# A change to a kernel

A Trainium2 kernel in raw Bass. Each change is traced through the code before it is run; then its result is given, and at the end why.

## The inputs

From the reference program:

~~~python
kernel_name = 'mk_xattn_seq_d4_seqx_r8_8b941d'
~~~

The reference program's inputs, by name, type and shape:

~~~text
x: float32 [8, 256, 256]
ctx_1024: float32 [8, 1601, 128]
pos_1xS: int32 [1, 256]
mask_BxS_ik0: int32 [8, 256]
mask_BxS2_bk0: bool [8, 1601]
L0_xattn_ln_in_w: float32 [256]
L0_xattn_ln_post_attn_w: float32 [256]
L0_xattn_ln_post_cross_w: float32 [256]
L0_xattn_v_qkv: float32 [256, 768]
L0_xattn_l_qkv: float32 [256, 768]
L0_xattn_v_dense: float32 [256, 256]
L0_xattn_l_dense: float32 [256, 256]
L0_xattn_cq_w: float32 [256, 128]
L0_xattn_ckv_w: float32 [128, 256]
L0_xattn_cdense_w: float32 [128, 256]
L0_xattn_v_gate: float32 [256, 688]
L0_xattn_v_up: float32 [256, 688]
L0_xattn_v_down: float32 [688, 256]
L0_xattn_l_gate: float32 [256, 688]
L0_xattn_l_up: float32 [256, 688]
L0_xattn_l_down: float32 [688, 256]
L1_xattn_ln_q_g: float32 [256]
L1_xattn_ln_q_b: float32 [256]
L1_xattn_Wq: float32 [256, 1024]
L1_xattn_Wkv: float32 [128, 2048]
L1_xattn_Wo: float32 [1024, 256]
L1_xattn_attn_gate: float32 [1]
L1_xattn_ln_ff_g: float32 [256]
L1_xattn_ln_ff_b: float32 [256]
L1_xattn_W1: float32 [256, 1024]
L1_xattn_W2: float32 [1024, 256]
L1_xattn_ff_gate: float32 [1]
L2_xattn_W_mem: float32 [256, 128]
L2_xattn_W_gate: float32 [256, 512]
L2_xattn_b_gate: float32 [256]
L2_xattn_norm_w: float32 [256]
L3_xattn_W_mem: float32 [256, 128]
L3_xattn_W_gate: float32 [256, 512]
L3_xattn_b_gate: float32 [256]
L3_xattn_norm_w: float32 [256]
~~~

## The kernel

This version passes the check below. Parts that the changes do not touch are left out, as marked.

~~~python
import numpy as np
import concourse.bass as bass
from concourse import mybir
from contextlib import ExitStack
F32, F32R, BF16 = mybir.dt.float32, mybir.dt.float32r, mybir.dt.bfloat16
I32, U8 = mybir.dt.int32, mybir.dt.uint8
ACT, ALU, AX = mybir.ActivationFunctionType, mybir.AluOpType, mybir.AxisListType
P = 128
B, S, D = 8, 256, 256
DC = D // P
C = 128
NK = 1601
KT = -(-NK // P)
KLAST = NK - (KT - 1) * P
NKP = NK + NK % 2
# ... lines 16 to 18 left out
NH = 16
SHD, CHD, XHD = D // NH, C // NH, 64
FF0, FF1 = 688, 1024
NG = NH // 4
NP = NH // 2
BIG = 1e30
EXP_LN = "natural_log_exp_and_others"
class Phase:
# ... lines 27 to 35 left out
    def sem(self, name):
        self.sems.append(self.nc.alloc_semaphore(f"{self.name}_{name}"))
        return self.sems[-1]
    def sems2(self, name):
        return [self.sem(f"{name}{k}") for k in range(2)]
    def sb(self, name, shape, dt=F32):
        return self.stack.enter_context(self.nc.sbuf_tensor(f"{self.name}_{name}", shape, dt))
# ... lines 43 to 55 left out
def first(b):
    return isinstance(b, int) and b == 0
def half(b, p):
    return b // 2 if isinstance(b, int) else (b - p) // 2
class Chain:
    def __init__(self, eng, sem, before):
        self.eng, self.sem, self.n = eng, sem, before
# ... lines 63 to 132 left out
def self_projections(nc, src, c, qk_d, v_d):
    with Phase(nc, "selfproj") as ph:
# ... lines 135 to 144 left out
        qk = ph.sb("qk", [P, 2, 4, S])
        qk_split = ph.sb("qk_split", [P, 2, 2, 4, S], F32R)
        v = ph.sb("v", [P, 2, 2, NH, 32])
        var_ps, qk_ps, rot_ps, v_ps = (ph.banks(n, k) for n, k in (("var", 1), ("qk", 2), ("rot", 2), ("v", 2)))
        x_ready, q_stored, v_stored = ph.sems2("x_ready"), ph.sems2("q_stored"), ph.sems2("v_stored")
# ... lines 150 to 152 left out
        qk_ready, raw_ready, rot_ready, turned = (ph.sem(n) for n in ("qk_ready", "raw_ready", "rot_ready", "turned"))
        rot_used, hi_ready, lo_ready = ph.sem("rot_used"), ph.sem("hi_ready"), ph.sem("lo_ready")
        v_ready, v_copied, v_set, out_free = (ph.sem(n) for n in ("v_ready", "v_copied", "v_set", "out_free"))
        with nc.Block() as block:
# ... lines 157 to 165 left out
            def _(pool):
                nc.gpsimd.memset(v[:], 0.0).then_inc(v_set, 1)
                pool.wait_ge(v_set, 1)
                nc.gpsimd.memset(v[:, :, :, :, SHD:SHD + 1], 1.0).then_inc(v_set, 1)
                pool.sem_inc(out_free, 2)
                with pool.Fori(0, B // 2) as i:
                    for p in range(2):
                        b = i * 2 + p
                        pool.wait_ge(hi_ready, b + 1)
                        nc.gpsimd.tensor_tensor(qk_split[:, p, 1], qk[:, p], qk_split[:, p, 0], ALU.subtract).then_inc(lo_ready, 1)
                        pool.wait_ge(lo_ready, b + 1)
                        for r in range(4):
                            pool.dma_start(qk_d[b, :, :, :, r], qk_split[32 * r:32 * r + 32, p].bitcast(F32)).then_inc(q_stored[p], 16)
                        pool.wait_ge(v_copied, b * 2 + 2 + PRIME)
                        pool.dma_start(v_d[b], v[:, p]).then_inc(v_stored[p], 16)
# ... lines 181 to 184 left out
            def _(act):
                act.preload_act_table_set(EXP_LN)
                prime(act, raw_ready, v_copied, ln_ready)
                def ahead(b, p):
                    act.wait_ge(x_ready[p], half(b, p) * 16 + 16)
                    act.wait_ge(var_ready, b + PRIME)
                    nc.scalar.activation(sq[:], x[:, p], ACT.Square).then_inc(sq_ready, 1)
                    act.wait_ge(var_ready, b + 1 + PRIME)
                    nc.scalar.activation(ln[:], var_ps[0][:, 0:S], ACT.Ln, bias=c["eps6"][:, 0:1]).then_inc(ln_ready, 1)
                    act.wait_ge(ln_ready, b + 1 + PRIME)
                    nc.scalar.activation(rs[:, p], ln[:], ACT.Exp, scale=-0.5).then_inc(rs_ready, 1)
                def main(b, p):
                    for m in range(4):
                        act.wait_ge(qk_ready, b * 4 + m + 1)
                        act.wait_ge(turned, b * 4 + m - 1 + PRIME)
                        nc.scalar.activation(raw[:, m % 2], qk_ps[m % 2][:, 0:S], ACT.Copy).then_inc(raw_ready, 1)
                    act.wait_ge(out_free, b + 1)
                    act.wait_ge(v_set, 2)
                    for t in range(2):
                        act.wait_ge(v_ready, b * 2 + t + 1 + PRIME)
# ... lines 205 to 212 stand in the diff
                dve.sem_inc(x_free, 2)
                prime(dve, turned, rot_used)
                def ahead(b, p):
# ... lines 216 to 227 left out
                def main(b, p):
                    dve.wait_ge(out_free, b + 1)
                    for m in range(4):
                        ch = m % 2
                        dve.wait_ge(raw_ready, b * 4 + m + 1 + PRIME)
                        nc.vector.tensor_tensor(by_cos[:, ch], raw[:, ch], c["cos"][:], ALU.mult)
                        dve.wait_ge(rot_ready, b * 4 + m + 1)
                        nc.vector.tensor_tensor(by_sin[:, ch], rot_ps[ch][:, 0:S], c["sin"][:], ALU.mult).then_inc(
# ... lines 236 to 241 stand in the diff
                prime(pe, v_ready, var_ready)
                def ahead(b, p):
                    pe.wait_ge(sq_ready, b + 1)
                    pe.wait_ge(ln_ready, b + PRIME)
                    for k in range(DC):
                        last = nc.tensor.matmul(var_ps[0][:, 0:S], c["mean"][:], sq[:, k], start=(k == 0), stop=(k == DC - 1))
                    last.then_inc(var_ready, 1)
# ... lines 249 to 275 left out
PRIME = 4
# ... lines 277 to 279 left out
def counted(eng, sem, n):
    if isinstance(n, int) and n <= 0:
        return
    eng.wait_ge(sem, n + PRIME)
def units(eng, per, ahead, step):
    ahead((0, 0, 0, 0))
    def batch(b, p, last=False):
        for g in range(per):
            if g + 1 < per:
                step((b, p, g, b * per + g), (b, p, g + 1, b * per + g + 1))
            elif not last:
                step((b, p, g, b * per + g), (b + 1, 1 - p, 0, b * per + per))
            else:
                step((b, p, g, b * per + g), None)
    with eng.Fori(0, B // 2 - 1) as i:
        batch(i * 2, 0)
# ... lines 296 to 301 stand in the diff
        return b, p, g + 1, n + 1
# ... lines 303 to 309 stand in the diff
        p0, p1 = ph.sb("p0", [P, 2, 4, S]), ph.sb("p1", [P, 2, 4, P])
# ... lines 311 to 317 stand in the diff
            ph.sem(n) for n in ("av_ready", "av_copied", "sum_ready", "ln_ready", "rsum_ready", "out_ready"))
        ROWS = (slice(0, 64), slice(64, P))
        TERMS = ((0, 0, 0), (16, 1, 0), (32, 1, 1), (48, 0, 1))
        def two_banks(ps, width):
            return ps[:].rearrange("p (i x) -> p i x", i=2)[:, :, 0:width]
        with nc.Block() as block:
# ... lines 324 to 352 stand in the diff
            def _(pool):
                prime(pool, out_ready)
                def step(u, nxt):
                    b, p, g, n = u
# ... lines 357 to 363 stand in the diff
                prime(act, p0_ready, p1_ready, av_copied, ln_ready, rsum_ready)
                def exponentials(u):
                    b, p, g, n = u
                    act.wait_ge(av_ready, n - 1 + PRIME)
                    act.wait_ge(s0_ready, n + 1 + PRIME)
                    nc.scalar.activation(p0[:, g % 2], s0_ps[:].rearrange("p (k s) -> p k s", k=4), ACT.Exp,
                                         scale=SHD ** -0.5).then_inc(p0_ready, 1)
                    act.wait_ge(s1_ready, n + 1 + PRIME)
                    nc.scalar.activation(p1[:, g % 2].rearrange("p (i k) s -> p i (k s)", i=2), two_banks(s1_ps, 2 * P), ACT.Exp,
                                         scale=SHD ** -0.5).then_inc(p1_ready, 1)
                def step(u, nxt):
                    b, p, g, n = u
                    act.wait_ge(av_ready, n + 1 + PRIME)
                    act.wait_ge(out_ready, n - 1 + PRIME)
                    nc.scalar.activation(av[:, g % 2], av_ps[:, 0:S], ACT.Copy).then_inc(av_copied, 1)
                    if nxt:
                        exponentials(nxt)
                    act.wait_ge(sum_ready, n + 1 + PRIME)
                    nc.scalar.activation(ln_sum[:], sum_ps[:, 0:S], ACT.Ln).then_inc(ln_ready, 1)
# ... lines 383 to 389 stand in the diff
                def maxima(u):
                    b, p, g, n = u
                    dve.wait_ge(diag_ready, n + PRIME)
                    for j in range(4):
                        dve.wait_ge(max_ready, n * 4 + j + 1 + PRIME)
                        nc.vector.tensor_reduce(negmax[:, j % 2 * 2 + j // 2], max_ps[j % 2][:, 0:3 * P].rearrange(
# ... lines 396 to 399 left out
                    dve.wait_ge(s1_ready, n - 1 + PRIME)
# ... lines 401 to 404 left out
                def ahead(u):
                    maxima(u)
                    maxima(following(u, NG))
# ... lines 408 to 427 stand in the diff
                                         start=False, stop=True).then_inc(max_ready, 1)
                def scores(u, t):
                    b, p, g, n = u
                    lo, w = t * P, S - t * P
                    ps = (s0_ps, s1_ps)[t]
                    if t == 0:
                        pe.wait_ge(diag_ready, n + 1 + PRIME)
                        pe.wait_ge(p0_ready, n + PRIME)
                    else:
# ... lines 437 to 444 stand in the diff
                                         start=False, stop=False)
                        last = nc.tensor.matmul(o, c["ones_r"][:], diag[:, g % 2, 2 * i:2 * i + 2, lo:S], start=False, stop=True)
                    last.then_inc(s1_ready if t else s0_ready, 1)
                def values(u, t):
                    b, p, g, n = u
                    if t == 0:
                        if g == 0:
                            pe.wait_ge(v_loaded[p], half(b, p) * 16 + 16)
# ... lines 453 to 467 left out
                def ahead(u):
                    for w in (u, following(u, NG)):
                        maxima(w, 0)
                        maxima(w, 1)
                    scores(u, 0)
                    scores(u, 1)
                def step(u, nxt):
                    after = nxt and following(nxt, NG)
                    if after:
                        maxima(after, 0)
                    values(u, 0)
                    if after:
                        maxima(after, 1)
                    values(u, 1)
                    if nxt:
# ... lines 483 to 489 stand in the diff
        self.loaded, self.stored = ph.sems2("ctx_loaded"), ph.sem("ctx_stored")
        self.mt_ready, self.read, self.steps, self.ready, self.hi_ready, self.lo_ready = (
            ph.sem(n) for n in ("mt_ready", "ctx_read", "ctx_steps", "ctx_ready", "ctx_hi_ready", "ctx_lo_ready"))
# ... lines 493 to 505 left out
    def load(self, sp, b):
        if b >= 2:
            sp.wait_ge(self.read, b - 1)
        sp.dma_start(self.ct[:, b % 2, :], self.src["ctx_t"][b]).then_inc(self.loaded[b % 2], 16)
        sp.dma_start(self.mk_words[:, b % 2, :], self.src["key_mask"][b].partition_broadcast(P)).then_inc(self.loaded[b % 2], 16)
    def store(self, sp, b):
        sp.wait_ge(self.lo_ready, b + 1)
        sp.dma_start(self.masked_d[b], self.split[:].bitcast(F32)).then_inc(self.stored, 16)
    def scalar_step(self, act, b):
        act.wait_ge(self.ready, b + 1)
        if b:
            act.wait_ge(self.stored, 16 * b)
        self.nc.scalar.activation(self.split[:, 0], self.out[:], ACT.Copy).then_inc(self.hi_ready, 1)
    def pool_step(self, pool, b):
        pool.wait_ge(self.hi_ready, b + 1)
        self.nc.gpsimd.tensor_tensor(self.split[:, 1], self.out[:], self.split[:, 0], ALU.subtract).then_inc(self.lo_ready, 1)
    def finish(self, sp):
        sp.wait_ge(self.stored, 16 * B)
    LINKS = 10
    def vector_step(self, dve, b, i):
# ... lines 526 to 532 left out
        elif i == 1:
            ch.link(nc.vector.tensor_scalar(valid[:], invalid[:], -1.0, 1.0, ALU.mult, ALU.add))
        elif i == 2:
# ... lines 536 to 539 left out
        elif i == 3:
            ch.link(nc.vector.scalar_tensor_tensor(kept[:], valid[:], stat[:, 2:3], self.ct[:, p, :], ALU.max, ALU.mult))
            dve.sem_inc(self.read, 1)
        elif i == 4:
# ... lines 544 to 557 left out
def residual_norm(nc, c, name, x_d, norm, w_norm, b_norm=None, attn_d=None, w_attn=None, experts=False, gate=None,
                  x_out_d=None, normed_d=None, w_proj=None, proj_d=None, split=False, scale_q=None):
    NE = 2 if experts else 1
    with Phase(nc, name) as ph:
# ... lines 562 to 576 left out
        loaded, at_loaded, w_ready = ph.sems2("loaded"), ph.sems2("at_loaded"), ph.sem("w_ready")
        stored, pr_stored = ph.sems2("stored"), ph.sems2("pr_stored")
# ... lines 579 to 586 left out
        pair = min(kp, 2)
        with nc.Block() as block:
            @block.sync
            def _(sp):
                prime(sp, *stored, *pr_stored)
# ... lines 592 to 609 left out
                def load(u):
                    load_attn(u)
                    load_x(u)
                    load_attn(following(u, 1))
                def step(u, nxt):
# ... lines 615 to 619 left out
                    if x_out_d is not None:
                        sp.wait_ge(x1_ready, b + 1 + PRIME)
                        sp.dma_start(x_out_d[b], x1[:, p]).then_inc(stored[p], 16)
                    if normed_d is not None:
                        sp.wait_ge(xn_ready, b + 1 + PRIME)
                        sp.dma_start(normed_d[b], xn[:, p]).then_inc(stored[p], 16)
# ... lines 626 to 628 left out
                units(sp, 1, load, step)
                for p in range(2):
                    if n_stored:
                        sp.wait_ge(stored[p], B // 2 * n_stored * 16 + PRIME)
# ... lines 633 to 635 left out
            def _(act):
# ... lines 637 to 640 left out
                def ahead(u):
                    b, p, _, _ = u
                    act.wait_ge(xc_ready, b + 1 + PRIME)
                    act.wait_ge(var_ready, b + PRIME)
                    nc.scalar.activation(sq[:], xc[:], ACT.Square).then_inc(sq_ready, 1)
# ... lines 646 to 653 left out
                def project(u):
# ... lines 655 to 657 left out
                    act.wait_ge(pr_stored[p], half(b, p) * 16 + PRIME)
                    for m in range(kpp):
                        act.wait_ge(pr_ready, b * kpp + m + 1 + PRIME)
                        src = pr_ps[m % 4][:, 0:pair * S].rearrange("p (m s) -> p m s", m=pair)
# ... lines 662 to 666 left out
                        else:
                            nc.scalar.activation(pr[:, p, pair * m:pair * m + pair], src, ACT.Copy).then_inc(pr_copied, 1)
# ... lines 669 to 671 left out
                def step(u, nxt):
                    if nxt:
                        ahead(nxt)
                    project(u)
                    if nxt:
                        statistics(nxt)
                units(act, 1, first_unit, step)
            @block.vector
            def _(dve):
# ... lines 681 to 683 left out
                def split_experts(u):
                    b, p, _, _ = u
                    dve.wait_ge(at_loaded[p], half(b, p) * 16 + 16)
# ... lines 687 to 692 left out
                def residual(u):
                    b, p, _, _ = u
                    dve.wait_ge(loaded[p], half(b, p) * 16 + 16)
                    if n_stored:
                        dve.wait_ge(stored[p], half(b, p) * 16 * n_stored + PRIME)
# ... lines 698 to 716 left out
                def normalise(u):
# ... lines 718 to 721 left out
                    dst = xs if norm == "layer" else xn[:, p]
# ... lines 723 to 737 left out
                def low_parts(u):
                    b, p, _, _ = u
                    dve.wait_ge(pr_stored[p], half(b, p) * 16 + PRIME)
# ... lines 741 to 752 left out
                def step(u, nxt):
                    if nxt:
                        residual(nxt)
                    if kp and split:
                        low_parts(u)
                    if nxt:
                        normalise(nxt)
                    if experts and nxt and following(nxt, 1):
                        split_experts(following(nxt, 1))
                units(dve, 1, first_unit, step)
            @block.tensor
            def _(pe):
# ... lines 765 to 767 left out
                def attend(u):
# ... lines 769 to 773 left out
                    else:
                        pe.wait_ge(at_loaded[p], half(b, p) * 16 + 16)
# ... lines 776 to 811 left out
                def step(u, nxt):
                    if nxt:
                        attend(nxt)
                    project(u)
                    if nxt:
                        statistics(nxt)
# ... lines 818 to 820 left out
def cross_attention_0(nc, src, c, q_d, out_d):
    with Phase(nc, "cross0") as ph:
# ... lines 823 to 825 left out
        ks = ph.sb("ks", [P, NG, NKP], F32R)
# ... lines 827 to 834 left out
        loaded, stored, w_ready = ph.sems2("loaded"), ph.sems2("stored"), ph.sem("w_ready")
        ln_ready, q_loaded, v_set, qd_set = ph.sem("ln_ready"), ph.sems2("q_loaded"), ph.sem("v_set"), ph.sem("qd_set")
# ... lines 837 to 843 left out
        ROWS = (slice(0, 64), slice(64, P))
# ... lines 845 to 860 left out
        with nc.Block() as block:
            @block.sync
            def _(sp):
# ... lines 864 to 867 left out
                def load(b, p):
                    counted(sp, probs_used, (b - 1) * NG * KT)
                    sp.dma_start(ct[:, p], src["ctx_t"][b]).then_inc(loaded[p], 16)
                def load_q(u):
# ... lines 872 to 874 left out
                    for j in range(4):
                        r = slice(32 * j, 32 * j + 32)
                        sp.dma_start(qd[r, g, j % 2].bitcast(F32), q_d[b, r, g, :]).then_inc(q_loaded[g % 2], 16)
                def ahead(u):
                    load(0, 0)
                    load_q(u)
                    load_q(following(u, NG))
                def step(u, nxt):
                    b, p, g, n = u
                    if g == 0 and not (isinstance(b, int) and b == B - 1):
                        load(b + 1, 1 - p)
                    after = nxt and following(nxt, NG)
                    if after:
                        load_q(after)
                    sp.wait_ge(out_ready, n + 1 + PRIME)
                    for j in range(4):
                        row = 32 * g + CHD * j
                        sp.dma_start(out_d[b, row:row + CHD, :], out[32 * j:32 * j + CHD, g % 2]).then_inc(stored[g % 2], 16)
                units(sp, NG, ahead, step)
                for s in stored:
                    sp.wait_ge(s, 64 * B * NG // 2 + PRIME)
            @block.gpsimd
            def _(pool):
# ... lines 898 to 913 left out
                def step(u, nxt):
                    b, p, g, n = u
                    if nxt:
                        diagonals(nxt)
                    pool.wait_ge(rsum_ready, n + 1 + PRIME)
                    pool.wait_ge(stored[g % 2], (b * 2 + g // 2) * 64 + PRIME)
                    nc.gpsimd.tensor_tensor(out[:, g % 2], av[:], rsum[:], ALU.mult).then_inc(out_ready, 1)
                units(pool, NG, diagonals, step)
            @block.scalar
            def _(act):
# ... lines 924 to 947 left out
                def exponentials(of_tile, r):
# ... lines 949 to 957 left out
                def copy_av(u):
# ... lines 959 to 961 left out
                    nc.scalar.activation(av[:], av_ps[:, 0:S], ACT.Copy).then_inc(av_copied, 1)
# ... lines 963 to 992 left out
                def ahead(u):
                    for i in range(2):
                        for h in range(2):
                            k_half(u, i, h)
                    for i in range(2):
                        for h in range(2):
                            k_half(following(u, NG), i, h)
                    for i in range(2):
                        values(u, i)
                    for r in range(2):
                        exponentials(tile(u, None, 0), r)
                    beside(u, following(u, NG), 1)
                def step(u, nxt):
                    for t in range(2, KT + 1):
                        beside(u, nxt, t)
                    if nxt:
                        beside(nxt, following(nxt, NG), 1, u)
                    else:
                        log_sum(u)
                        inverse_sum(u)
# ... lines 1013 to 1075 left out
                def step(u, nxt):
                    for t in range(1, KT + 1):
                        beside(u, nxt, t)
# ... lines 1079 to 1231 left out
def v_share(g):
    lo = (0, 4, 7, 10, 13)
    return range(lo[g % 4], lo[g % 4 + 1])
def cross_attention_1(nc, src, c, masked_d, q_d, out_d):
    with Phase(nc, "cross1") as ph:
# ... lines 1237 to 1251 left out
        loaded, q_loaded, stored = ph.sems2("loaded"), ph.sems2("q_loaded"), ph.sems2("stored")
# ... lines 1253 to 1262 left out
        ROWS = (slice(0, 64), slice(64, P))
# ... lines 1264 to 1282 left out
        with nc.Block() as block:
            @block.sync
            def _(sp):
# ... lines 1286 to 1289 left out
                def load(b, p):
                    counted(sp, probs_used, (b - 1) * NP * KT + EARLY - PRIME)
                    sp.dma_start(c_hi[:, p].bitcast(F32), masked_d[b, :, 0]).then_inc(loaded[p], 16)
                    sp.dma_start(c_lo[:, p].bitcast(F32), masked_d[b, :, 1]).then_inc(loaded[p], 16)
# ... lines 1294 to 1297 left out
                def ahead(u):
                    load(0, 0)
                    load_q(u)
                    load_q(following(u, NP))
                def step(u, nxt):
                    b, p, g, n = u
                    after = nxt and following(nxt, NP)
                    if after:
                        load_q(after)
                    if g == 0 and not (isinstance(b, int) and b == B - 1):
                        load(b + 1, 1 - p)
                    sp.wait_ge(out_ready, n + 1 + PRIME)
                    sp.dma_start(out_d[b, :, g, :], out[:, g % 2]).then_inc(stored[g % 2], 16)
# ... lines 1311 to 1314 left out
            def _(pool):
# ... lines 1316 to 1331 left out
                def result(u):
# ... lines 1333 to 1335 left out
                    pool.wait_ge(stored[g % 2], (b * (NP // 2) + g // 2) * 16 + PRIME)
                    nc.gpsimd.tensor_tensor(out[:, g % 2], av[:], rsum[:], ALU.mult).then_inc(out_ready, 1)
                def step(u, nxt):
                    for t in range(4, KT):
                        add(u, t)
                    if nxt:
                        if following(nxt, NP):
                            queries_low(following(nxt, NP))
                        for t in range(1, 4):
                            add(nxt, t)
                    result(u)
                def ahead(u):
                    queries_low(u)
                    queries_low(following(u, NP))
                    for t in range(1, 4):
                        add(u, t)
                units(pool, NP, ahead, step)
            @block.scalar
            def _(act):
# ... lines 1355 to 1357 left out
                for part in range(2):
                    cols = slice(part * NP * P, (part + 1) * NP * P)
                    nc.scalar.activation(w_hi[:, cols], w[:, cols], ACT.Copy).then_inc(w_hi_ready, 1)
                def k_high(u, i):
# ... lines 1362 to 1365 left out
                    nc.scalar.activation(k_hi[:, g % 2, k0:k0 + w], r_ps[K_BANK[i]][:, 0:w], ACT.Copy).then_inc(kh_ready, 1)
                def v_tile(hb, t, bank):
# ... lines 1368 to 1373 left out
                    nc.scalar.activation(v[0:w, h, t], r_ps[bank][0:w, :], ACT.Copy).then_inc(v_ready, 1)
# ... lines 1375 to 1385 left out
                def copy_av(u):
# ... lines 1387 to 1389 left out
                    nc.scalar.activation(av[:], av_ps[:, 0:S], ACT.Copy).then_inc(av_copied, 1)
# ... lines 1391 to 1397 left out
                def ahead(u):
                    second = following(u, NP)
                    for i in range(NC):
                        k_high(u, i)
                    for t in range(KT):
                        v_tile((0, 0, 0), t, t % 3)
                    for i in range(NC):
                        k_high(second, i)
                    for t in SETS[0]:
                        exponential(u, t)
# ... lines 1408 to 1426 left out
                def step(u, nxt):
                    for s in range(1, NS):
                        slot(u, nxt, s)
                    if nxt:
                        slot(nxt, following(nxt, NP), 0)
                    inverse_sum(u)
# ... lines 1433 to 1437 left out
            def _(dve):
# ... lines 1439 to 1443 left out
                def queries(u):
# ... lines 1445 to 1448 left out
                    dve.wait_ge(q_loaded[g % 2], (b * (NP // 2) + g // 2 + 1) * 16)
# ... lines 1450 to 1481 left out
                def ahead(u):
                    second = following(u, NP)
                    queries(u)
                    for i in range(NC):
                        k_low(u, i)
                    for q in range(NM):
                        maxima(u, q)
                    diagonals(u)
                    copy_shift(u)
                    queries(second)
                    for i in range(NC):
                        k_low(second, i)
# ... lines 1494 to 1514 left out
            def _(pe):
                prime(pe, kp_ready, vp_ready, max_ready, shift_ready, s_ready, probs_used, probs_used, sum_ready)
                def k_chunk(u, i):
                    b, p, g, n = u
                    k0, w = KCH[i]
                    if i == 0:
                        pe.wait_ge(loaded[p], half(b, p) * 32 + 32)
# ... lines 1522 to 1526 left out
                def v_tile(hb, t, bank):
                    b, p, h = hb
                    w = width(t)
                    pe.wait_ge(loaded[p], half(b, p) * 32 + 32)
# ... lines 1531 to 1535 left out
                def maxima(u, q):
# ... lines 1537 to 1543 left out
                    nc.tensor.matmul(r_ps[MAX_BANK[q]][:, 0:w], q_hi[ROWS[h], g % 2, t * P:(t + 1) * P],
                                     k_hi[ROWS[h], g % 2, k0:k0 + w], start=True, stop=True).then_inc(max_ready, 1)
# ... lines 1546 to 1641 left out
                def value_item(u, nxt, hb, t, j):
                    if j < 2:
                        pe.wait_ge(maxed, nxt[3] * NM + (6, 15)[j] + PRIME)
                    elif j == 3:
                        pe.wait_ge(shifted, nxt[3] + 1 + PRIME)
                    elif following(nxt, NP):
                        pe.wait_ge(k_ready, (nxt[3] + 1) * NC + 3 + PRIME)
                    v_tile(hb, t, V_BANK[j])
                def key_item(u, after, i):
# ... lines 1651 to 1653 left out
                    elif value_count(u, 1) is not None:
                        pe.wait_ge(v_ready, value_count(u, 1) + PRIME)
                    k_chunk(after, i)
                def slot(u, nxt, s, before):
                    after = nxt and following(nxt, NP)
# ... lines 1659 to 1665 left out
                    elif nxt:
# ... lines 1667 to 1683 left out
                def step(u, nxt):
                    for s in range(1, NS):
                        slot(u, nxt, s, None)
                    if nxt:
                        slot(nxt, following(nxt, NP), 0, u)
                    else:
                        sums(u)
                def start(u):
                    ahead(u)
                    slot(u, following(u, NP), 0, None)
                units(pe, NP, start, step)
def first_layer_tail(nc, src, c, x1_d, cross_d, masked_d, x3_d, q_d):
    kh = -(-FF0 // P)
    NH_ = 2 * kh
    KP = NP // 2
    with Phase(nc, "tail0") as ph:
        wa = ph.sb("wa", [P, D])
        wi = [ph.sb(f"wi{k}", [P, DC, kh * P]) for k in range(4)]
        wo, wq = ph.sb("wo", [P, NH_, D]), ph.sb("wq", [P, DC, NP * P])
# ... lines 1703 to 1709 left out
        pr = ph.sb("pr", [P, NP, S])
        in_ps, out_ps, at_ps, stat_ps, pr_ps = (
            ph.banks("in", 3), ph.banks("out", 1)[0], ph.banks("at", 1)[0], ph.banks("stat", 1)[0], ph.banks("pr", 2))
        VAR_C, VAR_A = slice(0, S), slice(S, 2 * S)
        wa_ready, wi_ready, wo_ready, wq_ready = (ph.sem(n) for n in ("wa_ready", "wi_ready", "wo_ready", "wq_ready"))
        loaded, x_stored, q_stored = ph.sems2("loaded"), ph.sems2("x_stored"), ph.sem("q_stored")
# ... lines 1716 to 1729 left out
        with nc.Block() as block:
            @block.sync
            def _(sp):
                def load(b):
                    wait(sp, x2_ready, b - 1)
                    sp.dma_start(at[:, b % 2], cross_d[b]).then_inc(loaded[b % 2], 16)
                    sp.dma_start(x1[:, b % 2], x1_d[b]).then_inc(loaded[b % 2], 16)
                sp.dma_start(wa[:], src["cdense"][:, 0]).then_inc(wa_ready, 16)
                load(0)
                for k, n in enumerate(("v_gate", "v_up", "l_gate", "l_up")):
                    sp.dma_start(wi[k][:], src[n]).then_inc(wi_ready, 16)
                load(1)
                masked.load_table(sp)
                masked.load(sp, 0)
# ... lines 1744 to 1746 left out
                for j in range(B + 2):
                    if batch(j + 2) is not None:
                        load(j + 2)
                    if batch(j + 1) is not None:
                        masked.load(sp, j + 1)
# ... lines 1752 to 1756 left out
                    if batch(j - 2) is not None:
                        sp.wait_ge(pr_copied, (j - 1) * KP)
# ... lines 1759 to 1782 left out
            def _(act):
# ... lines 1784 to 1800 left out
                def copy_query(b, m):
                    act.wait_ge(pr_ready, b * KP + m + 1)
                    wait(act, q_stored, 16 * b)
                    nc.scalar.activation(pr[:, 2 * m:2 * m + 2], pr_ps[m % 2][:].rearrange("p (m s) -> p m s", m=2), ACT.Copy
                                         ).then_inc(pr_copied, 1)
                inverse_a(0)
                for j in range(B + 2):
                    h, n, q1, q2 = batch(j), batch(j + 1), batch(j - 1), batch(j - 2)
                    for m in range(NH_):
                        if h is not None:
                            hidden(h, m)
# ... lines 1812 to 1824 stand in the diff
                masked.prime_vector(dve)
                def residual_a(b):
                    dve.wait_ge(loaded[b % 2], 32 * (b // 2 + 1))
# ... lines 1828 to 1860 left out
                def query(b):
# ... lines 1862 to 1867 left out
                    wait(dve, pr_ready, (b - 1) * KP)
# ... lines 1869 to 1892 left out
            def _(pe):
# ... lines 1894 to 1942 left out
                def project(b, m):
# ... lines 1944 to 1947 left out
                    wait(pe, pr_copied, b * KP + m - 1)
# ... lines 1949 to 1956 left out
                for j in range(B + 2):
                    h, n, q1, q2 = batch(j), batch(j + 1), batch(j - 1), batch(j - 2)
# ... lines 1959 to 1969 left out
                    if q2 is not None:
                        for m in range(KP):
                            project(q2, m)
                    if h is not None:
                        down(h)
def feed_forward(nc, src, c, name, x_d, normed_d, w_in, w_out, out_d, silu, gate=None, w_proj=None, proj_d=None):
    NE = 2 if silu else 1
    kh = w_out[0].shape[1]
    with Phase(nc, name) as ph:
# ... lines 1979 to 1988 left out
        loaded, stored, pr_stored, w_ready = ph.sems2("loaded"), ph.sems2("stored"), ph.sems2("pr_stored"), ph.sem("w_ready")
        xe_ready, in_ready, act_ready, hid_ready, down_ready, out_ready, pr_ready, pr_copied = (
            ph.sem(n) for n in ("xe_ready", "in_ready", "act_ready", "hid_ready", "down_ready", "out_ready", "pr_ready", "pr_copied"))
        n_loaded = ph.sems2("n_loaded")
        NB_ = NE * kh if silu else kh // 2
        n_weights = len(w_in) + NE + (proj_d is not None)
        with nc.Block() as block:
            @block.sync
            def _(sp):
# ... lines 1998 to 2015 left out
                def load(u):
                    load_normed(u)
                    load_x(u)
                    load_normed(following(u, 1))
                def step(u, nxt):
                    if nxt and following(nxt, 1):
                        load_normed(following(nxt, 1))
                    if nxt:
                        load_x(nxt)
                    b, p, _, _ = u
                    sp.wait_ge(out_ready, b + 1 + PRIME)
                    sp.dma_start(out_d[b], out[:, p]).then_inc(stored[p], 16)
                    if proj_d is not None:
                        sp.wait_ge(pr_copied, b + 1 + PRIME)
                        sp.dma_start(proj_d[b], pr[:, p]).then_inc(pr_stored[p], 16)
                units(sp, 1, load, step)
                for p in range(2):
                    sp.wait_ge(stored[p], B // 2 * 16 + PRIME)
# ... lines 2034 to 2036 left out
            def _(act):
# ... lines 2038 to 2053 left out
                def step(u, nxt):
                    b, p, _, _ = u
                    if nxt:
                        hidden(nxt)
                    if proj_d is not None:
                        act.wait_ge(pr_ready, b + 1 + PRIME)
                        act.wait_ge(pr_stored[p], half(b, p) * 16 + PRIME)
                        nc.scalar.activation(pr[:, p], pr_ps[0][:, 0:S], ACT.Copy).then_inc(pr_copied, 1)
                units(act, 1, hidden, step)
            @block.vector
            def _(dve):
# ... lines 2065 to 2067 left out
                def split(u):
                    b, p, _, _ = u
                    dve.wait_ge(n_loaded[p], half(b, p) * 16 + 16)
# ... lines 2071 to 2084 left out
                def step(u, nxt):
# ... lines 2086 to 2090 left out
                    dve.wait_ge(loaded[p], half(b, p) * 16 + 16)
                    dve.wait_ge(stored[p], half(b, p) * 16 + PRIME)
# ... lines 2093 to 2099 left out
                def ahead(u):
                    if silu:
                        split(u)
                        split(following(u, 1))
                        hidden(u)
                units(dve, 1, ahead, step)
            @block.tensor
            def _(pe):
                prime(pe, in_ready, down_ready, pr_ready)
                pe.wait_ge(w_ready, n_weights * 16)
                def hidden(u):
# ... lines 2111 to 2113 left out
                    else:
                        pe.wait_ge(n_loaded[p], half(b, p) * 16 + 16)
# ... lines 2116 to 2144 left out
def memory_layers(nc, src, c, q_d, x_d, out_d):
# ... lines 2146 to 2151 left out
    with Phase(nc, "mem") as ph:
        ct, cn = ph.sb("ct", [P, 4, NKP]), ph.sb("cn", [P, 4, KT, C])
        ct_r = ph.sb("ct_r", [P, 4, NKP], F32R)
        q2, q2_r = ph.sb("q2", [P, 4, S]), ph.sb("q2_r", [P, 2, S], F32R)
# ... lines 2156 to 2167 left out
        s_ps, max_ps, av_ps = ph.banks("s", 3), ph.banks("max", 2), ph.banks("av", 1)[0]
        g0_ps, g1_ps = ph.banks("g0", 1)[0], ph.banks("g1", 1)[0]
        keys_loaded, values_loaded = ([ph.sem(f"{n}{k}") for k in range(4)] for n in ("keys_loaded", "values_loaded"))
        w_ready, b_ready, stored = ph.sem("w_ready"), ph.sem("b_ready"), ph.sems2("stored")
# ... lines 2172 to 2191 left out
        with nc.Block() as block:
            @block.sync
            def _(sp):
                def load_keys(b):
# ... lines 2196 to 2198 left out
                    sp.dma_start(q2[:, b % 4], q_d[b]).then_inc(keys_loaded[b % 4], 16)
                def load_values(b):
                    if b >= 4:
                        wait(sp, f_ready, AT[2, b - 4] + 1)
                    sp.dma_start(cn[:, b % 4], src["ctx_n"][b]).then_inc(values_loaded[b % 4], 16)
                    sp.dma_start(x5[:, b % 4], x_d[b]).then_inc(values_loaded[b % 4], 16)
# ... lines 2205 to 2212 left out
                def store(b):
                    n = finished(AT[3, b]) - 1
                    sp.wait_ge(out_ready, AT[3, b] + 1)
                    sp.dma_start(out_d[b], out[:, n % 2]).then_inc(stored[n % 2], 16)
# ... lines 2217 to 2268 left out
            def _(act):
                act.preload_act_table_set(EXP_LN)
                act.wait_ge(b_ready, 2)
                def round_keys(j):
# ... lines 2273 to 2278 left out
                    nc.scalar.activation(ct_r[:, b % 4], ct[:, b % 4], ACT.Copy).then_inc(rounded, 1)
# ... lines 2280 to 2289 left out
                def copy_av(j):
                    act.wait_ge(probs_used, (j + 1) * NS)
                    wait(act, mem_ready, j)
                    nc.scalar.activation(av[:], av_ps[:, 0:S], ACT.Copy).then_inc(av_copied, 1)
# ... lines 2294 to 2317 left out
                def copy_query(j):
                    b = ORDER[j][1]
                    act.wait_ge(pr_ready, projected(j))
                    if b >= 4:
                        wait(act, s_ready, (AT[3, b - 4] + 1) * NS)
                    nc.scalar.activation(q3_r[:, b % 4], g1_ps[:, 0:S], ACT.Copy)
                    nc.scalar.activation(q3[:, b % 4], g1_ps[:, 0:S], ACT.Copy).then_inc(pr_copied, 1)
# ... lines 2325 to 2549 left out
def build(nc, src, out):
    def scratch(name, shape, dt=F32):
        return nc.dram_tensor("d_" + name, shape, dt, kind="Internal").ap()
    with ExitStack() as ctx:
# ... lines 2554 to 2574 left out
        qk_d = scratch("self_qk", [B, 2 * SHD, 2, 4, 4, S])
        v_d = scratch("self_v", [B, P, 2, NH, 32])
# ... lines 2577 to 2690 left out
~~~

## The check

Each version is built for the chip and then run in the instruction-level simulator with its race detector on. The run must end, and the outputs must be finite and agree with the reference within bounds. A version can fail by a data race, a semaphore race, a deadlock, NaN or inf, wrong values, a read of memory that it has not written, or a refusal by the build. The simulator fills memory that was never written with NaN and refuses most reads of bytes that still belong to an earlier tile.

## Change 1, to the kernel above

~~~diff
--- before.py
+++ after.py
@@ -205,8 +205,6 @@
                         nc.scalar.activation(v[:, p, t, :, 0:SHD],
                                              v_ps[t][:, 0:D].rearrange("p (h d) -> p h d", h=NH),
                                              ACT.Copy).then_inc(v_copied, 1)
-                    act.wait_ge(turned, b * 4 + 4 + PRIME)
-                    nc.scalar.activation(qk_split[:, p, 0], qk[:, p], ACT.Copy).then_inc(hi_ready, 1)
                 batches(act, ahead, main)
             @block.vector
             def _(dve):
@@ -236,6 +234,8 @@
                             rot_used, 1)
                         dve.wait_ge(rot_used, b * 4 + m + 1 + PRIME)
                         nc.vector.tensor_tensor(qk[:, p, m], by_cos[:, ch], by_sin[:, ch], ALU.add).then_inc(turned, 1)
+                    dve.wait_ge(turned, b * 4 + 4 + PRIME)
+                    nc.vector.tensor_copy(qk_split[:, p, 0], qk[:, p]).then_inc(hi_ready, 1)
                 batches(dve, ahead, main)
             @block.tensor
             def _(pe):
@@ -296,6 +296,12 @@
         batch(i * 2 + 1, 1)
     batch(B - 2, 0)
     batch(B - 1, 1, last=True)
+def each_unit(per, ahead, step):
+    def unit(n):
+        return (n // per, n // per % 2, n % per, n) if n < B * per else None
+    ahead(unit(0))
+    for n in range(B * per):
+        step(unit(n), unit(n + 1))
 def following(u, per):
     b, p, g, n = u
     if g + 1 < per:
@@ -303,7 +309,7 @@
     return None if isinstance(b, int) and b == B - 1 else (b + 1, 1 - p, 0, n + 1)
 def self_attention(nc, c, qk_d, v_d, out_d):
     with Phase(nc, "self") as ph:
-        qs, ks = ph.sb("qs", [P, 2, NP, S], F32R), ph.sb("ks", [P, 2, NP, S], F32R)
+        qs, ks = ph.sb("qs", [P, 3, NP, S], F32R), ph.sb("ks", [P, 3, NP, S], F32R)
         v = ph.sb("v", [P, 2, 2, NH, 32])
         negmax = ph.sb("negmax", [P, 4, 3])
         diag = ph.sb("diag", [P, 2, 4, S], F32R)
@@ -311,7 +317,8 @@
         av, ln_sum, rsum, out = ph.sb("av", [P, 2, S]), ph.sb("ln_sum", [P, S]), ph.sb("rsum", [P, S]), ph.sb("out", [P, 2, S])
         max_ps, s0_ps, s1_ps = ph.banks("max", 2), ph.banks("s0", 1, 1024)[0], ph.banks("s1", 1, 1024)[0]
         av_ps, sum_ps = ph.banks("av", 1)[0], ph.banks("sum", 1)[0]
-        q_loaded, v_loaded, stored = ph.sems2("q_loaded"), ph.sems2("v_loaded"), ph.sems2("stored")
+        first_loaded, q_loaded = [ph.sem(f"first_loaded{k}") for k in range(NG)], [ph.sem(f"q_loaded{k}") for k in range(3)]
+        v_loaded, stored = ph.sems2("v_loaded"), ph.sems2("stored")
         max_ready, maxed, negmax_ready, diag_ready = (ph.sem(n) for n in ("max_ready", "maxed", "negmax_ready", "diag_ready"))
         s0_ready, s1_ready, p0_ready, p1_ready = (ph.sem(n) for n in ("s0_ready", "s1_ready", "p0_ready", "p1_ready"))
         av_ready, av_copied, sum_ready, ln_ready, rsum_ready, out_ready = (
@@ -324,29 +331,38 @@
             @block.sync
             def _(sp):
                 prime(sp, *stored)
-                def load(b, p):
-                    counted(sp, s1_ready, (b - 1) * NG)
+                def load_heads(b, pairs, sem):
                     for i in range(2):
                         for row, q_term, k_term in TERMS:
                             to = slice(64 * i + row, 64 * i + row + SHD)
                             for dst, term, k in ((qs, q_term, 0), (ks, k_term, 1)):
-                                sp.dma_start(dst[to, p].bitcast(F32), qk_d[b, SHD * i:SHD * i + SHD, term, 2 * k:2 * k + 2].rearrange(
-                                    "d m r s -> d (m r) s")).then_inc(q_loaded[p], 16)
+                                sp.dma_start(dst[to, b % 3, pairs].bitcast(F32), qk_d[b, SHD * i:SHD * i + SHD, term, 2 * k:2 * k + 2].rearrange(
+                                    "d m r s -> d (m r) s")[:, pairs]).then_inc(sem, 16)
+                def load_values(b):
                     counted(sp, av_ready, (b - 1) * NG)
-                    sp.dma_start(v[:, p], v_d[b]).then_inc(v_loaded[p], 16)
+                    sp.dma_start(v[:, b % 2], v_d[b]).then_inc(v_loaded[b % 2], 16)
                 def ahead(u):
-                    load(0, 0)
-                    load(1, 1)
+                    for g in range(NG):
+                        load_heads(0, slice(2 * g, 2 * g + 2), first_loaded[g])
+                        if g == 0:
+                            load_values(0)
+                    load_heads(1, slice(0, NP), q_loaded[1])
+                    load_values(1)
+                    load_heads(2, slice(0, NP), q_loaded[2])
                 def step(u, nxt):
                     b, p, g, n = u
-                    if g == NG - 1 and not (isinstance(b, int) and b >= B - 2):
-                        load(b + 2, p)
+                    if g == NG - 1:
+                        if b + 3 < B:
+                            sp.wait_ge(s1_ready, (b + 1) * NG + PRIME)
+                            load_heads(b + 3, slice(0, NP), q_loaded[b % 3])
+                        if b + 2 < B:
+                            load_values(b + 2)
                     sp.wait_ge(out_ready, n + 1 + PRIME)
                     for j in range(4):
                         row = g % 2 * 64 + j * SHD
                         sp.dma_start(out_d[b, row:row + SHD, g // 2, :], out[32 * j:32 * j + SHD, g % 2]
                                      ).then_inc(stored[g % 2], 16)
-                units(sp, NG, ahead, step)
+                each_unit(NG, ahead, step)
                 for s in stored:
                     sp.wait_ge(s, 64 * B * NG // 2 + PRIME)
             @block.gpsimd
@@ -357,7 +373,7 @@
                     pool.wait_ge(rsum_ready, n + 1 + PRIME)
                     pool.wait_ge(stored[g % 2], (b * 2 + g // 2) * 64 + PRIME)
                     nc.gpsimd.tensor_tensor(out[:, g % 2], av[:, g % 2], rsum[:], ALU.mult).then_inc(out_ready, 1)
-                units(pool, NG, lambda u: None, step)
+                each_unit(NG, lambda u: None, step)
             @block.scalar
             def _(act):
                 act.preload_act_table_set(EXP_LN)
@@ -383,7 +399,7 @@
                     act.wait_ge(ln_ready, n + 1 + PRIME)
                     act.wait_ge(out_ready, n + PRIME)
                     nc.scalar.activation(rsum[:], ln_sum[:], ACT.Exp, scale=-1.0).then_inc(rsum_ready, 1)
-                units(act, NG, exponentials, step)
+                each_unit(NG, exponentials, step)
             @block.vector
             def _(dve):
                 prime(dve, maxed, diag_ready)
@@ -408,20 +424,22 @@
                 def step(u, nxt):
                     if nxt and following(nxt, NG):
                         maxima(following(nxt, NG))
-                units(dve, NG, ahead, step)
+                each_unit(NG, ahead, step)
             @block.tensor
             def _(pe):
                 prime(pe, max_ready, s0_ready, s1_ready, av_ready, sum_ready)
                 def maxima(u, jj):
                     b, p, g, n = u
-                    if g == 0 and jj == 0:
-                        pe.wait_ge(q_loaded[p], half(b, p) * 256 + 256)
+                    if b == 0 and jj == 0:
+                        pe.wait_ge(first_loaded[g], 256)
+                    elif g == 0 and jj == 0:
+                        pe.wait_ge(q_loaded[b % 3], 256 * (b // 3 + (b % 3 > 0)))
                     pe.wait_ge(maxed, n * 4 + 2 * jj + PRIME)
                     pair = 2 * g + jj
                     for t in range(2):
                         for i in range(2):
-                            nc.tensor.matmul(max_ps[i][:, t * P:t * P + (t + 1) * P], qs[ROWS[i], p, pair, t * P:(t + 1) * P],
-                                             ks[ROWS[i], p, pair, 0:(t + 1) * P], start=(t == 0), stop=False)
+                            nc.tensor.matmul(max_ps[i][:, t * P:t * P + (t + 1) * P], qs[ROWS[i], b % 3, pair, t * P:(t + 1) * P],
+                                             ks[ROWS[i], b % 3, pair, 0:(t + 1) * P], start=(t == 0), stop=False)
                     for i in range(2):
                         o = max_ps[i][:].rearrange("p (t s) -> p t s", t=2)[:, :, 0:P]
                         nc.tensor.matmul(o, c["ident_b"][:], c["causal"][:, 0, 0:P].unsqueeze(1).to_broadcast([P, 2, P]),
@@ -437,8 +455,8 @@
                         pe.wait_ge(p1_ready, n + PRIME)
                     for jj in range(2):
                         for i in range(2):
-                            nc.tensor.matmul(ps[:, i * 512 + jj * w:i * 512 + (jj + 1) * w], ks[ROWS[i], p, 2 * g + jj, lo:lo + P],
-                                             qs[ROWS[i], p, 2 * g + jj, lo:S], start=(jj == 0), stop=False)
+                            nc.tensor.matmul(ps[:, i * 512 + jj * w:i * 512 + (jj + 1) * w], ks[ROWS[i], b % 3, 2 * g + jj, lo:lo + P],
+                                             qs[ROWS[i], b % 3, 2 * g + jj, lo:S], start=(jj == 0), stop=False)
                     for i in range(2):
                         o = ps[:, i * 512:i * 512 + 2 * w].rearrange("p (j s) -> p j s", j=2)
                         nc.tensor.matmul(o[:, :, 0:P], c["ident_b"][:], c["causal_tb"][:, 0, 0:P].unsqueeze(1).to_broadcast([P, 2, P]),
@@ -483,7 +501,7 @@
                         scores(nxt, 0)
                         scores(nxt, 1)
                     sums(u)
-                units(pe, NG, ahead, step)
+                each_unit(NG, ahead, step)
 class MaskedContext:
     def __init__(self, nc, ph, src, c, masked_d):
         self.nc, self.src, self.c, self.masked_d = nc, src, c, masked_d
@@ -1812,13 +1830,14 @@
                         if m == 2 and q1 is not None:
                             masked.scalar_step(act, q1)
                     if q2 is not None:
-                        copy_query(q2, 0)
+                        for m in range(2):
+                            copy_query(q2, m)
                     if n is not None:
                         inverse_a(n)
                     if q1 is not None:
                         inverse_c(q1)
                     if q2 is not None:
-                        for m in range(1, KP):
+                        for m in range(2, KP):
                             copy_query(q2, m)
             @block.vector
             def _(dve):
~~~

### Trace

1. Diff in order.
 - self_projections, scalar: the hi copy into `qk_split[:, p, 0]` and its `turned` wait are removed.
 - self_projections, vector: the same wait and copy are added at the end of `main`, incrementing `hi_ready`.
 - `each_unit`: a full Python unroll over `B * per` units.
 - `qs`, `ks`: 2 slots become 3.
 - Semaphores: four `first_loaded`, three `q_loaded`.
 - SP: `load` is split into `load_heads` and `load_values`, with a new `ahead` and `step`.
 - Pool, scalar, vector and tensor switch to `each_unit`; PE waits and operands use `b % 3`.
 - tail0: two `copy_query` calls run ahead of `inverse_a(n)` and `inverse_c(q1)` instead of one.

2. Hi copy, read side. The vector engine writes `qk[:, p, m]` for m = 0..3, each `.then_inc(turned, 1)`. Then `dve.wait_ge(turned, b * 4 + 4 + PRIME)`: b=0 gives 8, which is 4 primed plus 4 adds. A same-engine read-after-write needs a semaphore according to the Trainium skill's VectorE page, and this is one. The copy therefore reads finished data.

3. Hi copy, write side. Could `qk_split[:, p, 0]` still be read by the pool DMAs of batch b-2? The vector `main` opens with `dve.wait_ge(out_free, b + 1)`, the same wait and count as the scalar `main` had before its copy. The line that raises `out_free` after the stores is left out, but the same threshold guards both positions. Pool's `wait_ge(hi_ready, b + 1)` still has a single producer, and `hi_ready` is not primed in the visible `prime` calls, as b + 1 requires. SBUF to SBUF on VectorE with an F32R output is an ordinary rounding copy; `lo` is computed from the stored `hi`, so a rounding difference is compensated.

4. The removed scalar wait: did it protect anything else? Scalar then runs on and writes `raw[:, m % 2]`, which waits `turned` at `b * 4 + m - 1 + PRIME`. For b+1, m=0 that is 4b+3 turned units, so unit 4b+2, the last user of raw slot 0, is finished. `v[:, p]` waits `out_free`. For `rs[:, p]`, its vector reader in `ahead(b)` feeds the projections of batch b, and scalar `main(b)` waited `qk_ready` at 4b+4, which follows them. The exact vector lines are left out. `sq` and `ln` have `var_ready` waits. No printed hazard remains.

5. `each_unit(4, ...)`: unit(0) = (0,0,0,0), unit(5) = (1,1,1,5), unit(31) = (7,1,3,31), unit(32) = None. `following` gives (b+1, 1-p, 0, n+1) from g=3, which agrees with `n // per % 2`. At b=7, g=3 it returns None. `half` takes its integer branch, b // 2. Pool's `(b * 2 + g // 2) * 64 + PRIME` is the same number as before. SP, pool, scalar, vector and PE all cover n = 0..31.

6. `load_heads` shapes. The source is [16, 4, 4, 256] with m limited to 2, merged to [16, 8, 256]; m steps 4·S and r steps S, so the merge is regular. `[:, pairs]` with 2g..2g+2 gives [16, 2, 256], equal to the destination `qs[to, b % 3, pairs]`. PE uses pair 2g+jj, so group g needs exactly these two. Rows: TERMS starts 0, 16, 32, 48 in each half of 64, so all 128 partitions of both tensors are filled.

7. Load counts. Each call issues 2·4·2 = 16 DMAs, 256 in all. For b=0, g=0..3, `wait_ge(first_loaded[g], 256)` is the full count. For others the formula `256 * (b // 3 + (b % 3 > 0))` gives b=1: 256, b=2: 256, b=3: 256, b=4: 512, b=5: 512, b=6: 512, b=7: 768. The producers are slot 0: batches 3, 6; slot 1: 1, 4, 7; slot 2: 2, 5. Batch 0 never touches `q_loaded[0]`, so 256 for batch 3 is its first fill. All counts match.

8. Could partial completions of two loads mix on one semaphore? Batch 4 uses `q_loaded[1]` and is issued in SP step b=1, g=3, after `s1_ready` reaches 8 + PRIME. PE had passed the batch 1 wait for 256 before those scores, so no earlier load is in flight. Middle trip b=4 issues batch 7 the same way, after 20 + PRIME.

9. Slot overwrite. Batch b+3 writes slot b % 3 after `s1_ready` of unit 4b+3. Scores t=1 of that unit is the last PE read of slot b; its maxima and t=0 scores are issued earlier. The Trainium skill's TensorE page says matmuls complete in program order, so the increment on the last one covers them. At b=4 the load of 7 occurs; at b=5, `b + 3 < B` is false.

10. Values. `load_values(b + 2)` waits `counted(sp, av_ready, (b + 1) * NG)`, the end of batch b in slot b % 2. Ahead calls give -4 and 0, both skipped, into unused slots. `v_loaded[p]` at half·16+16: batches 0, 2, 4, 6 give 16..64. The value matmuls are left out, but `v` keeps two slots and p = b % 2.

11. Deadlock in SP? At step n = 4b+3, SP waits `s1_ready` n+1 before storing unit n. PE produces it in step n-1 with `scores(nxt, 1)`. That step also does maxima of unit n+1, batch b+1, which was loaded in ahead or at SP's g = 3 step of batch b-2. Then `av_ready` n+1 comes from PE step n, whose maxima concern group 1 of batch b+1, already loaded. Pool's write of out slot for n waits the stores of n-2, issued already. Batch 3 is first needed by maxima in PE step 10, and SP issues it at step 3. No cycle.

12. Space: `qs` and `ks` grow from 16 to 24 KiB each. The phase's printed tiles are 48 + v 8 + diag 8 + p0 8 + p1 4 + av 2 + ln_sum 1 + rsum 1 + out 2, about 82 KiB plus constants, far below about 208 KiB. The phase has five more semaphores than before.

13. tail0. KP = 4. `copy_query(b, 1)` waits `pr_ready` 4b+2. PE runs `for m in range(KP): project(q2, m)`; m=1 waits `pr_copied` 4b+0, met by the previous batch. Does project(1) need `inverse_a(n)`? It directly follows project(0), which scalar already waited on before the inverses. Lines 1944 to 1947 are left out, so a wait there cannot be excluded, but none is shown. project(2) waits 4b+1 for bank 0 and project(3) 4b+2 for bank 1, both now met earlier. `pr_ps[m % 2]` uses banks 0 and 1, and `pr` keeps its `q_stored` wait. The remaining m = 2, 3 follow, so `pr_copied` still gains 4 per batch, and SP's `(j - 1) * KP` holds.

14. Weighing. No fault is found in the printed lines. The riskiest new access is the DMA of batch b+3 into slot b % 3, closed by `sp.wait_ge(s1_ready, (b + 1) * NG + PRIME)`. The remaining doubt is the unseen ordering in tail0 and of `rs` in self_projections. The forecast is a pass.

Verdict before the run: it passes the check (chance of passing: 87 in 100).

### Result

The version passed the check. It also gave the right result on a Trainium2 chip.

## Why change 1 passed

A near version failed with a semaphore race:

~~~text
SemaphoreRace: PE (I-2346) waits for semaphore $100 self_first_loaded >= 256, which can be met by SP (I-1006) (incremented it to 16), SP (I-1007) (incremented it to 32), SP (I-1008) (incremented it to 48), SP (I-1009) (incremented it to 64), SP (I-1010) (incremented it to 80), SP (I-1011) (incremented it to 96), SP (I-1012) (incremented it to 112), SP (I-1013) (incremented it to 128), SP (I-1014) (incremented it to 144), SP (I-1015) (incremented it to 160), SP (I-1016) (incremented it to 176), SP (I-1017) (incremented it to 192), SP (I-1018) (incremented it to 208), SP (I-1019) (incremented it to 224), SP (I-1020) (incremented it to 240), SP (I-1021) (incremented it to 256) and also by SP (I [cut]
~~~

From that version to this one (the hunks that bear on the fault; 2 others are left out):

~~~diff
--- before.py
+++ after.py
@@ -318,5 +318,5 @@
         max_ps, s0_ps, s1_ps = ph.banks("max", 2), ph.banks("s0", 1, 1024)[0], ph.banks("s1", 1, 1024)[0]
         av_ps, sum_ps = ph.banks("av", 1)[0], ph.banks("sum", 1)[0]
-        first_loaded, q_loaded = ph.sem("first_loaded"), [ph.sem(f"q_loaded{k}") for k in range(3)]
+        first_loaded, q_loaded = [ph.sem(f"first_loaded{k}") for k in range(NG)], [ph.sem(f"q_loaded{k}") for k in range(3)]
         v_loaded, stored = ph.sems2("v_loaded"), ph.sems2("stored")
         max_ready, maxed, negmax_ready, diag_ready = (ph.sem(n) for n in ("max_ready", "maxed", "negmax_ready", "diag_ready"))
@@ -344,5 +344,5 @@
                 def ahead(u):
                     for g in range(NG):
-                        load_heads(0, slice(2 * g, 2 * g + 2), first_loaded)
+                        load_heads(0, slice(2 * g, 2 * g + 2), first_loaded[g])
                         if g == 0:
                             load_values(0)
@@ -432,5 +432,5 @@
                     b, p, g, n = u
                     if b == 0 and jj == 0:
-                        pe.wait_ge(first_loaded, 256 * (g + 1))
+                        pe.wait_ge(first_loaded[g], 256)
                     elif g == 0 and jj == 0:
                         pe.wait_ge(q_loaded[b % 3], 256 * (b // 3 + (b % 3 > 0)))
~~~

The easiest place to break is the split first load. SP issues `load_heads(0, slice(2 * g, 2 * g + 2), first_loaded[g])` for four groups with no wait between them. Each call issues 2·4·2 = 16 DMAs of 16, so each semaphore has a total of exactly 256. `pe.wait_ge(first_loaded[g], 256)` therefore needs all sixteen DMAs of its own group and can be met by nothing else.

The near version used one `first_loaded` with `pe.wait_ge(first_loaded, 256 * (g + 1))`. Its message lists sixteen SP increments, I-1006 to I-1021, up to 256, "and also by SP". The rest is cut; the other increments are likely those of the next group. The Trainium skill's DMA page gives the rule: completion is not FIFO per issuing engine, and loads in flight on one semaphore can fill each other's count, so 256 would not prove that pairs 0 and 1 have landed. The simulator's message enforces the same rule.

Later loads may share `q_loaded[k]`. `sp.wait_ge(s1_ready, (b + 1) * NG + PRIME)` delays the load of batch b+3 until PE has finished the scores of batch b, which come after PE's wait on the slot's earlier load. That wait also protects the slot from being overwritten while PE still reads it.

The trace in hindsight. The forecast was right. Steps 7, 8 and 9 carry it, but step 7 only checks that 256 is "the full count". The question in step 8 about mixed completions is put only for `q_loaded`; the same question for the four back-to-back first loads, where the near version failed, is never asked.
Step 13 is false in "both now met earlier": copy m = 0 brings `pr_copied` to 4b+1 before the inverses in both versions. Only 4b+2, raised by copy m = 1, moves earlier.
The ordering of `rs` in step 4 and of `project` in step 13 rested partly on left-out lines. The simulator pass settles these for its check, and the chip run gave the right result. No chip run of the near version is shown.

To carry over. When one load is split into parts issued back to back, with a consumer waiting after each part, check that each part has its own semaphore or that an earlier part was waited on before the next is issued; without either, a cumulative threshold below the total does not identify which DMAs have landed.
